# A change to a kernel

A Trainium2 kernel in Tile for eight cores. Each change is traced through the code before it is run; then its result is given, and at the end why.

## The inputs

From the reference program:

~~~python
kernel_name = 'mk_recurrent_d1_jaxref_r4_7b965c'
~~~

The reference program's inputs, by name, type and shape, before any split over the cores:

~~~text
L0_attn_x: bfloat16 [4, 1024, 256]
L0_attn_time_mix_k: bfloat16 [256]
L0_attn_time_mix_v: bfloat16 [256]
L0_attn_time_mix_r: bfloat16 [256]
L0_attn_time_decay: bfloat16 [256]
L0_attn_time_first: bfloat16 [256]
L0_attn_Wk: bfloat16 [256, 256]
L0_attn_Wv: bfloat16 [256, 256]
L0_attn_Wr: bfloat16 [256, 256]
L0_attn_Wo: bfloat16 [256, 256]
L0_attn_ln_w: bfloat16 [256]
L0_attn_ln_b: bfloat16 [256]
L0_ffn_router_weight: bfloat16 [8, 256]
L0_ffn_correction_bias: bfloat16 [8]
L0_ffn_w_gate: bfloat16 [8, 256, 128]
L0_ffn_w_up: bfloat16 [8, 256, 128]
L0_ffn_w_down: bfloat16 [8, 128, 256]
L0_ffn_sw_gate: bfloat16 [256, 128]
L0_ffn_sw_up: bfloat16 [256, 128]
L0_ffn_sw_down: bfloat16 [128, 256]
~~~

## The kernel

This version passes the check below.

~~~python
import contextlib
import concourse.bass as bass
from concourse import mybir
from concourse.libnrt import PhysicalAddress, get_dma_mask_from_physical, logical_to_physical_core_id
from concourse.masks import make_identity
F32 = mybir.dt.float32
BF = mybir.dt.bfloat16
ALU = mybir.AluOpType
AF = mybir.ActivationFunctionType
AX = mybir.AxisListType
ET = mybir.EngineType
EPS = 1e-5
def input_shard_spec():
    return {"L0_attn_x": (("core_a", "core_b"), "hbm", None)}
def route(arm, rank, src=None):
    base = arm.logical - arm.logical % 8
    phys = lambda r: logical_to_physical_core_id(base + r, arm.node_id_4, trn_type="TRN2")
    pd = phys(rank)
    pa = PhysicalAddress.from_phys(pd, node_id=arm.node_id_4)
    mask = get_dma_mask_from_physical(int(arm) % 128 if src is None else phys(src), pd)
    return dict(pid=pa.pnc, routing_id=pa.rid, dma_engine_mask=mask)
def arrivals(arm, rank, srcs):
    return sum(bin(route(arm, rank, r)["dma_engine_mask"]).count("1") for r in srcs)
def kernel(tc, ins, outs):
    nc = tc.nc
    with contextlib.ExitStack() as st:
        body(tc, nc, ins, outs[0], st)
def body(tc, nc, ins, out, st):
    V, S, P, T, Y = nc.vector, nc.scalar, nc.gpsimd, nc.tensor, nc.sync
    x = ins["L0_attn_x"][:, :, :].flatten_outer_dims()
    cp = st.enter_context(tc.sbuf_pool(name="const", bufs=1))
    wk = st.enter_context(tc.sbuf_pool(name="work", bufs=8))
    pt = st.enter_context(tc.psum_pool(name="pt", bufs=2))
    pm = st.enter_context(tc.psum_pool(name="pm", bufs=4))
    pf = st.enter_context(tc.psum_pool(name="pf", bufs=2))
    dp = st.enter_context(tc.tile_pool(name="dram", bufs=1, space=bass.MemoryType.DRAM))
    st.enter_context(tc.manual_schedule(engines={ET.PE, ET.Activation, ET.DVE, ET.Pool, ET.SP}))
    def sb(shape, name, dt=F32):
        return cp.tile(shape, dt, name=name)
    stp = [sb([128, 1], f"stp{d}") for d in range(2)]
    hal = sb([128, 2], "hal", BF)
    rec = sb([128, 8, 4, 256], "rec", BF)
    P.memset(hal[:], 0.0)
    wn = [sb([128, 2, 256], f"wn{i}", BF) for i in range(4)]
    vec = sb([128, 7, 2], "vec", BF)
    rwn = sb([8, 256], "rwn", BF)
    xt = [sb([128, 2, 256], f"xt{h}", BF) for h in range(2)]
    xj = lambda j: xt[j // 2][:, j % 2, :]
    cb = sb([128, 8], "cb", BF)
    sg, su = sb([128, 2, 128], "sg", BF), sb([128, 2, 128], "su", BF)
    wg, wu = sb([128, 8, 2, 128], "wg", BF), sb([128, 8, 2, 128], "wu", BF)
    sd, wd = sb([128, 256], "sd", BF), sb([128, 8, 256], "wd", BF)
    def ldw(i, nm, q=Y):
        q.dma_start(out=wn[i][:], in_=ins["L0_attn_" + nm][:, :].rearrange("(p k) c -> p k c", k=2))
    def ldv(i, nm, q=Y):
        q.dma_start(out=vec[:, i, :], in_=ins["L0_attn_" + nm][:].rearrange("(p k) -> p k", k=2))
    for j in range(4):
        Y.dma_start(out=xj(j), in_=x[128 * j:128 * j + 128, :])
    Y.dma_start(out=rwn[:], in_=ins["L0_ffn_router_weight"][:, :])
    ldw(0, "Wk")
    ldv(0, "time_mix_k")
    ldv(1, "ln_w")
    ldv(2, "ln_b")
    ldw(2, "Wr")
    Y.dma_start(out=cb[:], in_=ins["L0_ffn_correction_bias"][:].unsqueeze(0).broadcast_to([128, 8]))
    ldv(3, "time_mix_r")
    def ldgu(w, nm, lo, hi):
        Y.dma_start(out=w[:, lo:hi], in_=ins["L0_ffn_" + nm][lo:hi, :, :].rearrange("e (p k) i -> p e k i", k=2))
    ldgu(wg, "w_gate", 0, 8)
    ldgu(wu, "w_up", 0, 4)
    Y.dma_start(out=sg[:], in_=ins["L0_ffn_sw_gate"][:, :].rearrange("(p k) i -> p k i", k=2))
    Y.dma_start(out=su[:], in_=ins["L0_ffn_sw_up"][:, :].rearrange("(p k) i -> p k i", k=2))
    junk = sb([128, 512], "junk", BF)
    V.memset(junk[:], 0.0)
    ident = sb([128, 128], "ident", BF)
    make_identity(nc, ident[:])
    ones = sb([128, 128], "ones", BF)
    P.memset(ones[:], 1.0)
    mhalf = sb([128, 4], "mhalf")
    P.memset(mhalf[:], -0.5)
    ldv(4, "time_mix_v", P)
    ldv(5, "time_decay", P)
    ldv(6, "time_first", P)
    ldw(1, "Wv", P)
    ldw(3, "Wo", P)
    cc = st.enter_context(tc.collective(replica_groups=[list(range(8))], shared_outs=[stp[0][:], stp[1][:], hal[:], rec[:]], sems=8))
    even = nc.vector.partition_id() % 2 == 0
    dmy = sb([128, 1], "dmy")
    S.activation(dmy[:], junk[:, 0:1], AF.Sqrt)
    warm = pm.tile([128, 512], F32, name="mm")
    def heat(n):
        for _ in range(n):
            T.matmul(warm[:], junk[:, 0:128], junk[:], start=True, stop=True)
    vf = sb([128, 2, 2], "vf")
    mx = [sb([128, 2, 2], f"mx{i}") for i in range(3)]
    mxv = sb([128, 2], "mxv")
    ww = {i: sb([128, 2, 2, 256], f"ww{i}", BF) for i in (0, 2)}
    wv = sb([128, 2, 256], "wv", BF)
    wo = sb([128, 2, 256], "wo", BF)
    vslot = {0: 0, 2: 3}
    def wT(i, ps):
        for k in range(2):
            for r in range(2):
                T.transpose(ps[:, k, r * 128:(r + 1) * 128], wn[i][:, r, k::2], ident[:])
    def wev(i, ps, ks, ws=(0, 1)):
        for k in ks:
            for w in ws:
                S.activation(ww[i][:, w, k, :], ps[:, k, :], AF.Identity, scale=mx[i][:, w, k:k + 1])
    def mixv(i):
        V.tensor_copy(mx[i][:, 0, :], vec[:, vslot[i], :])
        V.tensor_scalar(mx[i][:, 1, :], vec[:, vslot[i], :], -1.0, 1.0, ALU.mult, ALU.add)
    bst = sb([128, 4, 6], "bst")
    mv = sb([128, 4, 2], "mv")
    va = sb([128, 4], "va")
    rs = sb([128, 2, 4], "rs")
    xn = sb([128, 4, 256], "xn", BF)
    xr = sb([128, 4, 256], "xr", BF)
    xT = sb([128, 2, 512], "xT", BF)
    rwT = sb([128, 2, 8], "rwT", BF)
    heat(5)
    rps = pf.tile([128, 2, 8], BF, name="ffn")
    xps_ = []
    for h in range(2):
        xps = pt.tile([128, 2, 256], BF, name="tp")
        for j in range(2):
            for k in range(2):
                T.transpose(xps[:, k, j * 128:(j + 1) * 128], xj(2 * h + j)[:, k::2], ident[:])
        xps_.append(xps)
    S.copy(xT[:, :, 0:256], xps_[0][:])
    for k in range(2):
        T.transpose(rps[:, k, :], rwn[:, k::2], ident[0:8, 0:8])
    heat(2)
    rs1, rs2 = rs[:, 0, :], rs[:, 1, :]
    def xr_(j, eng=V):
        eng.tensor_scalar(xr[:, j, :], xj(j), mv[:, j, 0:1], rs2[:, j:j + 1], ALU.subtract, ALU.mult)
    def xn_(j):
        V.tensor_scalar(xn[:, j, :], xj(j), mv[:, j, 0:1], rs1[:, j:j + 1], ALU.subtract, ALU.mult)
    def var2(hs):
        V.tensor_scalar(va[:, hs], mv[:, hs, 1], 1.0 + EPS, EPS * EPS, ALU.mult, ALU.add)
        S.activation(va[:, hs], va[:, hs], AF.Sqrt)
    lo, hi2 = slice(0, 2), slice(2, 4)
    V.bn_stats(bst[:, 0, :], xj(0))
    V.bn_stats(bst[:, 1, :], xj(1))
    V.bn_aggr(mv[:, 0, :], bst[:, 0, :])
    V.bn_stats(bst[:, 2, :], xj(2))
    V.bn_aggr(mv[:, 1, :], bst[:, 1, :])
    V.bn_stats(bst[:, 3, :], xj(3))
    var2(lo)
    S.copy(xT[:, :, 256:512], xps_[1][:])
    V.bn_aggr(mv[:, 2, :], bst[:, 2, :])
    V.tensor_copy(rwT[:], rps[:])
    V.bn_aggr(mv[:, 3, :], bst[:, 3, :])
    V.reciprocal(rs2[:, lo], va[:, lo])
    var2(hi2)
    S.activation(dmy[:], junk[:, 0:1], AF.Silu)
    xr_(0)
    xr_(1)
    V.reciprocal(rs2[:, hi2], va[:, hi2])
    mixv(0)
    xr_(2)
    xr_(3)
    P.tensor_copy(vf[:], vec[:, 1:3, :])
    P.tensor_scalar(rs1[:], mv[:, :, 1], EPS, None, ALU.add)
    P.tensor_tensor(rs1[:], rs1[:], mhalf[:], ALU.pow)
    lg = pf.tile([128, 5, 8], F32, name="ffn")
    wkv = pt.tile([128, 4, 256], BF, name="tp")
    wps, vps = wkv[:, 0:2, :], wkv[:, 2:4, :]
    wT(0, wps)
    for k in range(2):
        T.matmul(lg[:, 4, :], ones[:], rwT[:, k, :], start=(k == 0), stop=(k == 1))
    for j in range(4):
        for k in range(2):
            T.matmul(lg[:, j, :], xT[:, k, j * 128:(j + 1) * 128], rwT[:, k, :], start=(k == 0), stop=(k == 1))
    wT(1, vps)
    rws, l1, sc, sfc = sb([128, 8], "rws"), sb([128, 4, 8], "l1"), sb([128, 4, 8], "sc"), sb([128, 4, 8], "sfc")
    l1r = sb([128, 4, 8], "l1r")
    bc_e = lambda ap: ap.unsqueeze(2).broadcast_to([128, 4, 8])
    bc_j = lambda ap: ap.unsqueeze(1).broadcast_to([128, 4, 8])
    V.tensor_scalar(ww[0][:, 0, 0, :], wps[:, 0, :], mx[0][:, 0, 0:1], None, ALU.mult)
    wev(0, wps, [0], [1])
    V.tensor_copy(rws[:], lg[:, 4, :])
    hc = sb([128, 2], "hc", BF)
    aT = sb([128, 2, 512], "aT", BF)
    nT = sb([128, 2, 512], "nT", BF)
    arp = [pm.tile([128, 512], BF, name="mm") for k in range(2)]
    wro = pt.tile([128, 4, 256], BF, name="tp")
    rps_r, ops = wro[:, 0:2, :], wro[:, 2:4, :]
    for j in range(4):
        for k in range(2):
            T.transpose(arp[k][:, j * 128:(j + 1) * 128], xr[:, j, k::2], ident[:])
        T.transpose(ops[:, j // 2, j % 2 * 128:(j % 2 + 1) * 128], wn[3][:, j % 2, j // 2::2], ident[:])
    wT(2, rps_r)
    for k in range(2):
        V.tensor_scalar(aT[:, k, :], arp[k][:], vf[:, 0, k:k + 1], vf[:, 1, k:k + 1], ALU.mult, ALU.add)
    wev(0, wps, [1])
    V.tensor_tensor(l1[:], bc_j(rws[:]), bc_e(mv[:, :, 0]), ALU.mult)
    V.tensor_copy(hc[:], aT[:, :, 511])
    V.tensor_tensor(l1[:], lg[:, 0:4, :], l1[:], ALU.subtract)
    mixv(2)
    V.scalar_tensor_tensor(l1[:], l1[:], 1e-20, bc_e(rs1), ALU.add, ALU.mult)
    S.activation(sc[:], l1[:], AF.Silu)
    decay, first = sb([128, 2], "decay"), sb([128, 2], "first")
    tv, sl, sln = sb([128, 2, 2], "tv"), sb([128, 2, 2], "sl"), sb([128, 2, 2], "sln")
    xn_(0)
    V.reciprocal(l1r[:], l1[:])
    xn_(1)
    df = [sb([128, 512], f"df{k}", BF) for k in range(2)]
    xv_ = [sb([128, 512], f"xv{k}", BF) for k in range(2)]
    def diff(k):
        P.tensor_tensor(df[k][:, 1:512], aT[:, k, 1:512], aT[:, k, 0:511], ALU.subtract)
    diff(0)
    for arm in tc.SwitchCoreId([ET.Pool], n=512):
        r = arm.logical % 8
        if r % 2 == 0:
            cc.remote_dma(hal[:], hc[:], remote_sem=cc.sems[0], local_sem=cc.sems[7], **route(arm, r + 1))
        else:
            cc.wait_inc(cc.sems[0], arrivals(arm, r, [r - 1]), acquire=[hal[:]])
    P.tensor_copy(mxv[:], vec[:, 4, :])
    P.memset(wu[0:1, 4, 0, 0:1], 0.0)
    ldgu(wu, "w_up", 4, 8)
    diff(1)
    for k in range(2):
        P.tensor_tensor(df[k][:, 0:1], aT[:, k, 0:1], hal[:, k:k + 1], ALU.subtract)
    P.memset(wd[0:1, 0, 0:1], 0.0)
    Y.dma_start(out=wd[:], in_=ins["L0_ffn_w_down"][:, :, :].rearrange("e i h -> i e h"))
    Y.dma_start(out=sd[:], in_=ins["L0_ffn_sw_down"][:, :])
    P.tensor_scalar(df[1][:], df[1][:], mxv[:, 1:2], None, ALU.mult)
    wev(2, rps_r, [0])
    wev(2, rps_r, [1])
    def kr_main(i, pss, ks=(0, 1)):
        for k in ks:
            for d, ps in enumerate(pss):
                dd = slice(d * 128, (d + 1) * 128)
                T.matmul(ps[:], ww[i][:, 0, k, dd], aT[:, k, :], start=(k == 0), stop=False, skip_group_check=True)
                T.matmul(ps[:, 1:512], ww[i][:, 1, k, dd], aT[:, k, 0:511], start=False, stop=False, skip_group_check=True)
    def kr_halo(i, pss):
        for d, ps in enumerate(pss):
            for k in range(2):
                T.matmul(ps[:, 0:1], ww[i][:, 1, k, d * 128:(d + 1) * 128], hal[:, k:k + 1], start=False, stop=(k == 1), skip_group_check=True)
    Kp = [pm.tile([128, 512], F32, name="mm") for d in range(2)]
    kr_main(0, Kp)
    hhs = {}
    def gu(j, u, mid=None, evac=None):
        tsl = slice(j * 128, (j + 1) * 128)
        es = [8] if u == 2 else range(4 * u, 4 * u + 4)
        n = len(es)
        gp = pm.tile([128, 4, 128], F32, name="mm")
        up = pm.tile([128, 4, 128], F32, name="mm") if u < 2 else gp[:, 1:2, :]
        for dst, w, ws in ((gp, wg, sg), (up, wu, su)):
            if mid is not None and dst is up:
                mid()
            for q, e in enumerate(es):
                for k in range(2):
                    lw = ws[:, k, :] if e == 8 else w[:, e, k, :]
                    T.matmul(dst[:, q, :], lw, nT[:, k, tsl], start=(k == 0), stop=(k == 1))
        a = wk.tile([128, 4, 128], BF, name="a")
        S.activation(a[:, 0:n, :], gp[:, 0:n, :], AF.Silu)
        hh = wk.tile([128, 4, 128], BF, name="hh" if u < 2 else "hs")
        hhs[j, u] = hh
        if evac is not None:
            us = wk.tile([128, 4, 128], BF, name="us")
            S.copy(us[:], up[:])
            return lambda: evac.tensor_tensor(hh[:], a[:], us[:], ALU.mult)
        return lambda: V.tensor_tensor(hh[:, 0:n, :], a[:, 0:n, :], up[:, 0:n, :], ALU.mult)
    def cmul(j, u, eng):
        hcb = wk.tile([128, 4, 128], BF, name="hcb")
        eng.tensor_tensor(hcb[:], hhs[j, u][:], cB[:, j, 4 * u:4 * u + 4, :], ALU.mult)
        hhs[j, u] = hcb
    ffns = {}
    def down(j):
        ffns[j] = pf.tile([128, 256], F32, name="ffn")
        for e in [8] + list(range(8)):
            hh = hhs[j, 2] if e == 8 else hhs[j, e // 4]
            T.matmul(ffns[j][:], hh[:, 0 if e == 8 else e % 4, :], sd[:] if e == 8 else wd[:, e, :], start=e == 8, stop=e == 7)
    Kb = sb([128, 2, 512], "Kb", BF)
    Rb, RV = sb([128, 2, 512], "Rb", BF), sb([128, 2, 512], "RV", BF)
    SS, zz = sb([128, 2, 512], "SS", BF), sb([128, 2, 512], "zz", BF)
    hi, sm = sb([128, 8, 2], "hi"), sb([128, 8, 2], "sm")
    gs, g2, gm = sb([128, 8], "gs"), sb([128, 8], "g2"), sb([128, 4, 2], "gm")
    mk, m8, mr = sb([128, 4, 8], "mk"), sb([128, 4, 8], "m8"), sb([128, 4, 8], "mr")
    e0, dn, comb = sb([128, 4, 8], "e0"), sb([128, 4], "dn"), sb([128, 4, 8], "comb", BF)
    V.tensor_tensor(sc[:], sc[:], l1r[:], ALU.mult)
    xn_(2)
    V.tensor_tensor(sfc[:], sc[:], bc_j(cb[:]), ALU.add)
    s4 = sfc[:].rearrange("p j (g q t) -> p (j g) q t", g=2, q=2)
    xn_(3)
    V.tensor_scalar(tv[:], vec[:, 5:7, :], 1e-20, None, ALU.add)
    S.activation(sl[:], tv[:], AF.Silu)
    S.activation(sln[:], tv[:], AF.Silu, scale=-1.0)
    S.copy(wv[:], vps)
    Rp = [pm.tile([128, 512], F32, name="mm") for d in range(2)]
    kr_main(2, Rp, [0])
    kr_halo(0, Kp)
    for d in range(2):
        S.copy(Kb[:, d, :], Kp[d][:])
    nps = pf.tile([128, 2, 512], BF, name="ffn")
    for k in range(2):
        for j in range(4):
            T.transpose(nps[:, k, j * 128:(j + 1) * 128], xn[:, j, k::2], ident[:])
    S.activation(df[0][:], df[0][:], AF.Identity, scale=mxv[:, 0:1])
    for k in (1, 0):
        P.tensor_tensor(xv_[k][:, 1:512], df[k][:, 1:512], aT[:, k, 0:511], ALU.add)
        P.tensor_tensor(xv_[k][:, 0:1], df[k][:, 0:1], hal[:, k:k + 1], ALU.add)
    kr_main(2, Rp, [1])
    kr_halo(2, Rp)
    for d in range(2):
        S.activation(Rb[:, d, :], Rp[d][:], AF.Tanh, scale=0.5)
    V.tensor_tensor(hi[:], s4[:, :, :, 0], s4[:, :, :, 1], ALU.max)
    V.tensor_tensor(sm[:], s4[:, :, :, 0], s4[:, :, :, 1], ALU.add)
    V.tensor_tensor(gs[:], hi[:, :, 0], hi[:, :, 1], ALU.add)
    V.tensor_tensor(g2[:], sm[:, :, 0], sm[:, :, 1], ALU.max)
    V.tensor_tensor(gs[:], gs[:], g2[:], ALU.max)
    gsv = gs[:].rearrange("p (j g) -> p j g", g=2)
    V.tensor_tensor(gm[:, :, 0], gsv[:, :, 0], gsv[:, :, 1], ALU.is_ge)
    V.tensor_tensor(gm[:, :, 1], gsv[:, :, 0], gsv[:, :, 1], ALU.is_lt)
    V.tensor_tensor(mk[:].rearrange("p j (g q) -> p (j g) q", g=2), sfc[:].rearrange("p j (g q) -> p (j g) q", g=2),
                    gm[:].rearrange("p j g -> p (j g)").unsqueeze(2).broadcast_to([128, 8, 4]), ALU.mult)
    V.tensor_copy(nT[:, 0, :], nps[:, 0, :])
    for j in range(4):
        V.max(m8[:, j, :], mk[:, j, :])
    V.tensor_copy(nT[:, 1, :], nps[:, 1, :])
    V.memset(m8[:, :, 2:8], 1e30)
    V.reciprocal(decay[:], tv[:, 0, :])
    V.reciprocal(first[:], sln[:, 1, :])
    for j in range(4):
        V.match_replace(out=mr[:, j, :], in_to_replace=m8[:, j, :], in_values=mk[:, j, :], imm_value=-1e30)
    V.tensor_tensor(decay[:], sl[:, 0, :], decay[:], ALU.mult)
    V.scalar_tensor_tensor(first[:], sl[:, 1, :], -1.0, first[:], ALU.mult, ALU.mult)
    V.scalar_tensor_tensor(e0[:], mr[:], -1e30, sc[:], ALU.is_equal, ALU.mult)
    V.tensor_reduce(dn[:], e0[:], AX.X, ALU.add)
    V.tensor_scalar(dn[:], dn[:], 1e-20, None, ALU.add)
    V.reciprocal(dn[:], dn[:])
    V.tensor_tensor(comb[:], e0[:], bc_e(dn[:]), ALU.mult)
    hh00 = gu(0, 0, evac=V)
    cps = pt.tile([8, 512], BF, name="tp")
    cT = sb([8, 512], "cT", BF)
    def comb_T():
        for j in range(4):
            T.transpose(cps[:, j * 128:(j + 1) * 128], comb[:, j, :], ident[:])
        S.copy(cT[:], cps[:])
    hh01 = gu(0, 1, comb_T, P)
    cd = dp.tile([4, 8, 128], BF, name="cd")
    Y.dma_start(out=cd[:].rearrange("j e t -> e j t"), in_=cT[:].rearrange("e (j t) -> e j t", j=4))
    cB = sb([128, 4, 8, 128], "cB", BF)
    for j in range(4):
        Y.dma_start(out=cB[:, j, :, :], in_=cd[j:j + 1, :, :].broadcast_to([128, 8, 128]))
    hh02 = gu(0, 2)
    se = [sb([128, 1], f"se{d}") for d in range(2)]
    def scan(d, init, lo=0, hi=512):
        V.tensor_tensor_scan(SS[:, d, lo:hi], decay[:, d:d + 1].broadcast_to([128, hi - lo]), Kb[:, d, lo:hi], init, ALU.mult, ALU.add)
    with tc.If(even):
        scan(0, 0.0)
        V.tensor_copy(se[0][:], SS[:, 0, 511:512])
    hh00()
    for d in range(2):
        for arm in tc.SwitchCoreId([ET.Pool], n=512):
            r = arm.logical % 8
            if r % 2 == 0:
                cc.remote_dma(stp[d][:], se[d][:], remote_sem=cc.sems[1 + d], local_sem=cc.sems[7], **route(arm, r + 1))
            else:
                cc.wait_inc(cc.sems[1 + d], arrivals(arm, r, [r - 1]), acquire=[stp[d][:]])
        if d == 0:
            hh01()
            with tc.If(even) as branch:
                scan(1, 0.0)
                V.tensor_copy(se[1][:], SS[:, 1, 511:512])
            with branch.Else():
                scan(0, stp[0][:])
    hh02()
    V.tensor_scalar(Rb[:], Rb[:], 0.5, 0.5, ALU.mult, ALU.add)
    hh10 = gu(1, 0)
    Vp = [pf.tile([128, 512], F32, name="ffn") for d in range(2)]
    for k in (1, 0):
        for d, ps in enumerate(Vp):
            T.matmul(ps[:], wv[:, k, d * 128:(d + 1) * 128], xv_[k][:], start=(k == 1), stop=(k == 0))
    for d in range(2):
        S.copy(RV[:, d, :], Vp[d][:])
    P.tensor_tensor(RV[:, 0, :], Rb[:, 0, :], RV[:, 0, :], ALU.mult)
    P.tensor_tensor(RV[:, 1, :], Rb[:, 1, :], RV[:, 1, :], ALU.mult)
    cmul(0, 0, P)
    hh10()
    with tc.If(even == 0):
        scan(1, stp[1][:], 0, 256)
    hh11 = gu(1, 1)
    def first_S(d):
        S.activation(zz[:, d, :], SS[:, d, :], AF.Identity, scale=first[:, d:d + 1])
    first_S(0)
    hh11()
    gu(1, 2)()
    cmul(0, 1, V)
    with tc.If(even == 0):
        scan(1, SS[:, 1, 255:256], 256)
    cmul(1, 0, P)
    cmul(1, 1, P)
    hh20 = gu(2, 0)
    hh20()
    V.tensor_tensor(zz[:, 0, :], zz[:, 0, :], Kb[:, 0, :], ALU.add)
    first_S(1)
    V.tensor_tensor(zz[:, 1, :], zz[:, 1, :], Kb[:, 1, :], ALU.add)
    for d in range(2):
        V.tensor_tensor(zz[:, d, :], zz[:, d, :], RV[:, d, :], ALU.mult)
    gu(2, 1)()
    gu(2, 2)()
    S.copy(wo[:].rearrange("d r (p k) -> d r k p", k=2), ops.rearrange("d r (k p) -> d r k p", k=2))
    ss = {}
    def ypsum(j):
        y = pt.tile([128, 256], F32, name="tp")
        for d in range(2):
            T.matmul(y[:], zz[:, d, j * 128:(j + 1) * 128], wo[:, d, :], start=(d == 0), stop=(d == 1))
        return y
    def yadd(j, y):
        ss[j] = wk.tile([128, 256], BF, name="s")
        V.tensor_tensor(ss[j][:], y[:], xn[:, j, :], ALU.add)
    def ymat(j):
        yadd(j, ypsum(j))
    gs_ = {}
    def down_g(j):
        down(j)
        gs_[j] = wk.tile([128, 256], BF, name="g")
        S.activation(gs_[j][:], ffns[j][:], AF.Silu)
    def fin(j):
        V.tensor_tensor(ss[j][:], ss[j][:], gs_[j][:], ALU.mult)
        V.tensor_tensor(rec[:, 0, j, :], ss[j][:], xj(j), ALU.add)
    def send(j, cs=slice(0, 256), n=1):
        for arm in tc.SwitchCoreId([ET.Pool], n=512):
            r = arm.logical % 8
            if r:
                cc.remote_dma(rec[:, r, j, cs], rec[:, 0, j, cs], remote_sem=cc.sems[3 + j], local_sem=cc.sems[7], **route(arm, 0))
            elif n:
                cc.wait_inc(cc.sems[3 + j], n * arrivals(arm, 0, range(1, 8)), acquire=[rec[:, 1:8, j, :]])
    ov = out[:, :, :].flatten_outer_dims().rearrange("(r j p) c -> p r j c", r=8, j=4)
    pid_s = nc.sync.partition_id()
    def store(j, r0=0, r1=8):
        Y.dma_start(out=ov[:, r0:r1, j, :], in_=rec[:, r0:r1, j, :], cond=(pid_s == 0))
    def tail(j):
        fin(j)
        send(j)
        store(j, 0, 1)
        store(j, 1, 8)
    down_g(0)
    cmul(2, 0, P)
    hh30 = gu(3, 0, lambda: ymat(0))
    tail(0)
    cmul(2, 1, P)
    hh30()
    down_g(1)
    ymat(1)
    tail(1)
    cmul(3, 0, P)
    gu(3, 1)()
    ymat(2)
    def down_h(j):
        gs_[j] = []
        for h in range(2):
            hs = slice(h * 128, (h + 1) * 128)
            fh = pf.tile([128, 128], F32, name="ffn")
            for n, e in enumerate(list(range(8)) + [8]):
                hh = hhs[j, 2] if e == 8 else hhs[j, e // 4]
                T.matmul(fh[:], hh[:, 0 if e == 8 else e % 4, :], sd[:, hs] if e == 8 else wd[:, e, hs], start=n == 0, stop=n == 8)
            g = wk.tile([128, 128], BF, name="gh")
            S.activation(g[:], fh[:], AF.Silu)
            gs_[j].append(g)
    def tail_h(j, mid=None):
        for h, g in enumerate(gs_[j]):
            hs = slice(h * 128, (h + 1) * 128)
            if mid is not None and h == 1:
                mid[1]()
            V.tensor_tensor(ss[j][:, hs], ss[j][:, hs], g[:], ALU.mult)
            if mid is not None and h == 0:
                mid[0]()
            V.tensor_tensor(rec[:, 0, j, hs], ss[j][:, hs], xj(j)[:, hs], ALU.add)
            send(j, hs, 2 * h)
    down_h(2)
    hh32 = gu(3, 2)
    y3 = ypsum(3)
    tail_h(2, [lambda: cmul(3, 1, V), hh32])
    yadd(3, y3)
    store(2, 0, 1)
    down_h(3)
    tail_h(3)
    store(2, 1, 8)
    store(3, 0, 1)
    store(3, 1, 8)
    for arm in tc.SwitchCoreId([ET.Pool], n=512):
        r = arm.logical % 8
        n = 6 * arrivals(arm, 0, [r]) if r else 0
        if r % 2 == 0:
            n += 3 * arrivals(arm, r + 1, [r])
        cc.wait_inc(cc.sems[7], n, acquire_for_writing=[rec[:, 0, :, :], hc[:], se[0][:], se[1][:]], block_collective=True)
~~~

## The check

Each version is built for the chip and then run in the instruction-level simulator with its race detector on. The run must end, and the outputs must be finite and agree with the reference within bounds. A version can fail by a data race, a semaphore race, a deadlock, NaN or inf, wrong values, a read of memory that it has not written, or a refusal by the build. The simulator fills memory that was never written with NaN and refuses most reads of bytes that still belong to an earlier tile. Tile gives a tile its slot at its first write; tiles of one tag take their slots in the order in which the code first writes them, while other ready work may be reordered; a deadlock over slots is found when the kernel is built. The race detector takes semaphore waits and drains, with what follows from them, as order. Queue order serves between TensorE's matmuls and transposes, except in the row-tile case below; on another engine it does not order a compute instruction's write after an earlier compute instruction's read, whatever the distance. It also counts as data races, when nothing orders them, two engines on one PSUM bank and 32-partition quadrant, reads included; two matmuls from different row tiles of one tiling mode into one bank and quadrant; and two Pool instructions in which different Q7 cores both read or both write the same 16 partitions, the cores being counted from each operand's start partition. A wait on an engine's compute instruction covers its earlier compute instructions. Most reads of SBUF or PSUM bytes last written under another tensor's name are refused, padding included.

## Change 1, to the kernel above

~~~diff
--- before.py
+++ after.py
@@ -72,6 +72,8 @@
     Y.dma_start(out=su[:], in_=ins["L0_ffn_sw_up"][:, :].rearrange("(p k) i -> p k i", k=2))
     junk = sb([128, 512], "junk", BF)
     V.memset(junk[:], 0.0)
+    e0 = sb([128, 4, 9], "e0")
+    V.memset(e0[:, :, 8:9], 1e-20)
     ident = sb([128, 128], "ident", BF)
     make_identity(nc, ident[:])
     ones = sb([128, 128], "ones", BF)
@@ -129,7 +131,7 @@
     S.copy(xT[:, :, 0:256], xps_[0][:])
     for k in range(2):
         T.transpose(rps[:, k, :], rwn[:, k::2], ident[0:8, 0:8])
-    heat(2)
+    heat(1)
     rs1, rs2 = rs[:, 0, :], rs[:, 1, :]
     def xr_(j, eng=V):
         eng.tensor_scalar(xr[:, j, :], xj(j), mv[:, j, 0:1], rs2[:, j:j + 1], ALU.subtract, ALU.mult)
@@ -171,7 +173,6 @@
     for j in range(4):
         for k in range(2):
             T.matmul(lg[:, j, :], xT[:, k, j * 128:(j + 1) * 128], rwT[:, k, :], start=(k == 0), stop=(k == 1))
-    wT(1, vps)
     rws, l1, sc, sfc = sb([128, 8], "rws"), sb([128, 4, 8], "l1"), sb([128, 4, 8], "sc"), sb([128, 4, 8], "sfc")
     l1r = sb([128, 4, 8], "l1r")
     bc_e = lambda ap: ap.unsqueeze(2).broadcast_to([128, 4, 8])
@@ -188,6 +189,9 @@
     for j in range(4):
         for k in range(2):
             T.transpose(arp[k][:, j * 128:(j + 1) * 128], xr[:, j, k::2], ident[:])
+        if j == 1:
+            wT(1, vps)
+    for j in range(4):
         T.transpose(ops[:, j // 2, j % 2 * 128:(j % 2 + 1) * 128], wn[3][:, j % 2, j // 2::2], ident[:])
     wT(2, rps_r)
     for k in range(2):
@@ -201,9 +205,9 @@
     S.activation(sc[:], l1[:], AF.Silu)
     decay, first = sb([128, 2], "decay"), sb([128, 2], "first")
     tv, sl, sln = sb([128, 2, 2], "tv"), sb([128, 2, 2], "sl"), sb([128, 2, 2], "sln")
+    mixv(2)
+    V.reciprocal(l1r[:], l1[:])
     xn_(0)
-    V.reciprocal(l1r[:], l1[:])
-    xn_(1)
     df = [sb([128, 512], f"df{k}", BF) for k in range(2)]
     xv_ = [sb([128, 512], f"xv{k}", BF) for k in range(2)]
     def diff(k):
@@ -278,12 +282,12 @@
     hi, sm = sb([128, 8, 2], "hi"), sb([128, 8, 2], "sm")
     gs, g2, gm = sb([128, 8], "gs"), sb([128, 8], "g2"), sb([128, 4, 2], "gm")
     mk, m8, mr = sb([128, 4, 8], "mk"), sb([128, 4, 8], "m8"), sb([128, 4, 8], "mr")
-    e0, dn, comb = sb([128, 4, 8], "e0"), sb([128, 4], "dn"), sb([128, 4, 8], "comb", BF)
+    dn, comb = sb([128, 4], "dn"), sb([128, 4, 8], "comb", BF)
     V.tensor_tensor(sc[:], sc[:], l1r[:], ALU.mult)
-    xn_(2)
+    xn_(1)
     V.tensor_tensor(sfc[:], sc[:], bc_j(cb[:]), ALU.add)
     s4 = sfc[:].rearrange("p j (g q t) -> p (j g) q t", g=2, q=2)
-    xn_(3)
+    xn_(2)
     V.tensor_scalar(tv[:], vec[:, 5:7, :], 1e-20, None, ALU.add)
     S.activation(sl[:], tv[:], AF.Silu)
     S.activation(sln[:], tv[:], AF.Silu, scale=-1.0)
@@ -307,6 +311,7 @@
         S.activation(Rb[:, d, :], Rp[d][:], AF.Tanh, scale=0.5)
     V.tensor_tensor(hi[:], s4[:, :, :, 0], s4[:, :, :, 1], ALU.max)
     V.tensor_tensor(sm[:], s4[:, :, :, 0], s4[:, :, :, 1], ALU.add)
+    xn_(3)
     V.tensor_tensor(gs[:], hi[:, :, 0], hi[:, :, 1], ALU.add)
     V.tensor_tensor(g2[:], sm[:, :, 0], sm[:, :, 1], ALU.max)
     V.tensor_tensor(gs[:], gs[:], g2[:], ALU.max)
@@ -326,11 +331,10 @@
         V.match_replace(out=mr[:, j, :], in_to_replace=m8[:, j, :], in_values=mk[:, j, :], imm_value=-1e30)
     V.tensor_tensor(decay[:], sl[:, 0, :], decay[:], ALU.mult)
     V.scalar_tensor_tensor(first[:], sl[:, 1, :], -1.0, first[:], ALU.mult, ALU.mult)
-    V.scalar_tensor_tensor(e0[:], mr[:], -1e30, sc[:], ALU.is_equal, ALU.mult)
+    V.scalar_tensor_tensor(e0[:, :, 0:8], mr[:], -1e30, sc[:], ALU.is_equal, ALU.mult)
     V.tensor_reduce(dn[:], e0[:], AX.X, ALU.add)
-    V.tensor_scalar(dn[:], dn[:], 1e-20, None, ALU.add)
     V.reciprocal(dn[:], dn[:])
-    V.tensor_tensor(comb[:], e0[:], bc_e(dn[:]), ALU.mult)
+    V.tensor_tensor(comb[:], e0[:, :, 0:8], bc_e(dn[:]), ALU.mult)
     hh00 = gu(0, 0, evac=V)
     cps = pt.tile([8, 512], BF, name="tp")
     cT = sb([8, 512], "cT", BF)
~~~

### Trace

1. The diff, hunk by hunk.
- Hunk 1 allocates `e0` early as `[128, 4, 9]` fp32 in the `const` pool, and VectorE memsets column 8 to 1e-20.
- Hunk 2 changes `heat(2)` to `heat(1)`: one matmul fewer into `warm` (tag `mm`).
- Hunks 3 and 4 move `wT(1, vps)` from after the `lg` matmuls into the `arp` loop after `j == 1`, and split the `ops` transposes into their own loop. They touch the `wkv` and `wro` banks of tag `tp`, and the `arp` tiles of tag `mm`.
- Hunk 5 adds a `mixv(2)`, puts the `l1r` reciprocal before `xn_(0)`, and drops `xn_(1)` from that place.
- Hunk 6 removes the late `e0`, replaces `xn_(2)` by `xn_(1)` and `xn_(3)` by `xn_(2)`.
- Hunk 7 puts `xn_(3)` after the `sm` add.
- Hunk 8 writes `e0[:, :, 0:8]`, drops the `+ 1e-20` on `dn`, and reads eight columns for `comb`.

2. `e0`. Does the reduction read a byte that nobody wrote? `V.tensor_reduce(dn[:], e0[:], AX.X, ALU.add)` reads columns 0 to 8 for each of four j. Columns 0 to 7 come from the `scalar_tensor_tensor` just above, column 8 from `V.memset(e0[:, :, 8:9], 1e-20)`. All 9 x 4 fp32 are covered, under one name. The sum is the old sum plus 1e-20, as the removed line gave. The output `e0[:, :, 0:8]` is a stepped view with row step 9; `mr` and `sc` have shape `[128, 4, 8]`, so the shapes agree. The operands are SBUF fp32 at 4-byte multiples. The data of `e0` grow by 16 bytes per partition. Closed by the memset line.

3. `heat(1)`. `warm` is read by nobody, and the first `heat(5)` still writes it with `start=True`. Only timing changes.

4. `wT(1, vps)`. It writes `wkv[:, 2:4, :]`. `wkv` is 4 x 256 bf16 = 2048 bytes, one bank, which also holds `wps`. Could PE now write that bank while VectorE reads `wps` in `V.tensor_scalar(ww[0][:, 0, 0, :], wps[:, 0, :], ...)` or ScalarE reads it in `wev(0, wps, [0], [1])`? Both are traced before the moved transposes and belong to the same tile, whose accesses from two engines on one bank Tile serializes. PE therefore waits for those two reads. Do they wait on later PE work? They need `mx[0]` from `mixv(0)`, and `wT(0, wps)`, both earlier. No cycle.

5. Does the moved transpose spoil `wps` data that `wev(0, wps, [1])` reads later? The Trainium skill's page on PSUM says that a transpose of 2-byte elements clears the bank's bits and overwrites its own words; clearing bits leaves data alone. Each `ps[:, k, r*128:(r+1)*128]` is 128 consecutive elements starting on a 4-byte boundary, so the pairs land correctly. `wps` bytes stay. The reader of `vps`, `S.copy(wv[:], vps)`, comes later in the text.

6. The split `ops` loop. For j = 0..3 it writes `ops[:, j//2, (j%2)*128 ...]`: (0,0), (0,128), (1,0), (1,128), the same set. Slots of `tp` (two): `xps` 0, `xps` 1, `wkv`, `wro`. `wkv` is first written in `wT(0)`, still before `wro` in the `ops` loop. The order of first writes is unchanged, and `wro` needs `xps_[1]` released by `S.copy(xT[:, :, 256:512], ...)`, which is earlier. For `mm`, `arp[0]` and `arp[1]` follow `warm` as before.

7. The second `mixv(2)`. The old call, between the `l1` subtract and the `l1` scale, is not in any minus line, and the hunk offsets (+4 on both sides of it) confirm that it stays. So `mx[2]` is written twice by VectorE with the same values from `vec[:, 3, :]`. Both writes precede it in the text, so the read depends on the last. Harmless repetition.

8. `xn_`. Who reads `xn`, and is each j written before? First reader:
`T.transpose(nps[:, k, j * 128:(j + 1) * 128], xn[:, j, k::2], ident[:])`, for k = 0, 1 and j = 0..3. It stands after `kr_halo(0, Kp)` and the two `S.copy(Kb...)`.
- j = 0: `xn_(0)` after the `l1r` reciprocal, earlier. Written.
- j = 1: `xn_(1)` after `V.tensor_tensor(sc[:], sc[:], l1r[:], ...)`, earlier. Written.
- j = 2: `xn_(2)` after the `s4` line, earlier. Written.
- j = 3: `xn_(3)` after the `sm` add. The text order is: `nps` transposes, `S.activation(df[0]...)`, the `xv_` loop, `kr_main(2, Rp, [1])`, `kr_halo(2, Rp)`, the `Rb` tanh, `hi`, `sm`, then `xn_(3)`.

9. Is `xn[:, 3, :]` then really unwritten when the transposes are traced? `xn = sb([128, 4, 256], "xn", BF)` is never memset, and `xn_(j)` writes only slice j. No other line writes it. Tile derives dependencies from traced order, so the j = 3 transposes see no writer; `xn_(3)` becomes a later write that must wait for the earlier read. Could VectorE still run ahead and fill it? No: Tile orders that write after the two reads, so the order is fixed the wrong way on every schedule.

10. What follows. At j = 3, PE reads 256 bf16 per partition of bytes that nobody wrote, in `const` with `bufs=1`, holding the simulator's NaN. Those reach `nps[:, k, 384:512]`, then `nT`, then `gu(3, u)`, if the run got that far. The write that comes afterwards serves only `yadd(3)`. No race arises, since the dependency is tracked, and no cycle: `xn_(3)` waits for PE work whose inputs lie earlier.

11. Weighing. The early `e0`, the moved `wT(1)` and the doubled `mixv(2)` all hold. The read of `xn[:, 3, :]` by the `nps` transposes before its writer is certain on every core and every schedule. It should be met first as a read of never-written memory; a report as NaN is the nearest alternative, because the fill is NaN. The forecast is a failure at that transpose.

Verdict before the run: it reads memory that it has not written, or goes out of bounds (chance of passing: 3 in 100).

### Result

The version produced NaN or inf.

~~~text
concourse.bass_interp.WorkerFailure: Worker process crashed during simulation: 1 (exit code 1), 2 (exit code 1), 3 (exit code 1), 4 (exit code 1), 5 (exit code 1), 7 (exit code 1), 8 (exit code 1)
Worker 1 raised bass_rust.NonfiniteError: ffn_885 has 16384 nan elements, 25%
(The other workers' errors are in this exception's `raised`, and on stderr.)
~~~

## Trying a fix

Steps 9 and 10 found this: the `nps` transposes read `xn[:, 3, :]` before `xn_(3)`. `ffn_885` is then likely `nps`: the copy of `nps[:, 0, :]` reads 128 x 512 = 65536 elements, and the j = 3 block is 128 x 128 = 16384, 25%. The writer must precede them.

~~~diff
--- before.py
+++ after.py
@@ -290,4 +290,7 @@
     xn_(2)
     V.tensor_scalar(tv[:], vec[:, 5:7, :], 1e-20, None, ALU.add)
+    V.tensor_tensor(hi[:], s4[:, :, :, 0], s4[:, :, :, 1], ALU.max)
+    V.tensor_tensor(sm[:], s4[:, :, :, 0], s4[:, :, :, 1], ALU.add)
+    xn_(3)
     S.activation(sl[:], tv[:], AF.Silu)
     S.activation(sln[:], tv[:], AF.Silu, scale=-1.0)
@@ -310,7 +313,4 @@
     for d in range(2):
         S.activation(Rb[:, d, :], Rp[d][:], AF.Tanh, scale=0.5)
-    V.tensor_tensor(hi[:], s4[:, :, :, 0], s4[:, :, :, 1], ALU.max)
-    V.tensor_tensor(sm[:], s4[:, :, :, 0], s4[:, :, :, 1], ALU.add)
-    xn_(3)
     V.tensor_tensor(gs[:], hi[:, :, 0], hi[:, :, 1], ALU.add)
     V.tensor_tensor(g2[:], sm[:, :, 0], sm[:, :, 1], ALU.max)
~~~

All four slices of `xn` are now written before the `nps` transposes. VectorE has no instruction between the `tv` line and `hi`, so its order, with `xn_(3)` behind `sm`, is the one the change chose. The moved lines need only `s4`, `mv`, `rs1` and `xj(3)`, all earlier, and add no tile or slot. The remaining risk is a fault hidden by the NaN, such as the nine-column `e0` or the moved `wT(1, vps)`; both traced clean. Chance of passing: 91 in 100.

The patched version passed the check.

The run confirms that writing `xn[:, 3, :]` before the `nps` transposes is enough to pass; the patched version was not run on a chip. The patch cures the fault and keeps VectorE's instruction order, so no part of the change is given up. The transposes for j = 3 now wait for `xn_(3)`, which the data requires. Moving `xn_(3)` alone to just above the `tv` line would also mend it, but would put it ahead of `hi` and `sm`.

## Why change 1 failed

Tile takes dependencies from the traced order, so a writer traced after its reader becomes a write that waits for that read, and the reader gets whatever the bytes held. In the original kernel `xn_(3)` stood just before the `tv` line, above the `nps` transposes, and protected the read.

A chip (not run) would be harmed too: the code makes `nT` columns 384 to 511 come from whatever bytes `xn` held, so the FFN inputs of tokens 384 to 511 would be stale.

The trace in hindsight. Steps 8 to 10 decided the case and hold: they place `xn_(3)` after the transposes and close the idea that VectorE could run ahead. One false forecast stands in step 11, "a failure at that transpose", together with the kind of failure that it and the verdict put first, a refused read of unwritten memory. The run reported NaN, which step 11 held only as the nearest alternative, and it was found in a tile of tag `ffn`, so the transposes had run. The patched version keeps the edits that steps 2 to 7 judge, and its pass bears out that they are harmless in this check.

To carry over. When a change moves per-slice writes of one tile later, find the first reader of each slice in the code's order, the last index included, since Tile turns a writer traced after its reader into a write that waits for that read.
